# Layer-1 scratch operands of the Vector engine moved from SBUF into PSUM, with a shorter early-chunk chain

A Trainium2 kernel in raw Bass, reviewed for correctness before it was run.

## The reference

~~~python
import numpy as np
import jax
import jax.numpy as jnp
def _softmax(x, axis=-1):
    return jax.nn.softmax(x, axis=axis)
def _gelu(x):
    return jax.nn.gelu(x, approximate=True)
def _silu(x):
    return jax.nn.silu(x)
def _sigmoid(x):
    return jax.nn.sigmoid(x)
def _layernorm(x, axis=-1, eps=1e-05):
    m = jnp.mean(x, axis=axis, keepdims=True)
    v = jnp.var(x, axis=axis, keepdims=True)
    return (x - m) / jnp.sqrt(v + eps)
def _scatter_add(tgt, idx, src, axis=0):
    return tgt.at[idx].add(src)
def _segment_sum(src, seg, n):
    return jax.ops.segment_sum(src, seg, n)
kernel_name = 'mk_gnn_preln_d2_gnn_r8_0a64fb'
def setup_inputs(seed: int=0):
    np.random.seed(seed)
    _w = jnp.asarray
    def _rec_inputs():
        import jax
        import jax.numpy as jnp
        _gk = jax.random.key(seed)
        x = -0.0005121 + 1.001 * jax.random.normal(jax.random.fold_in(_gk, 1), (12500, 32), jnp.float32)
        _s = jax.random.randint(jax.random.fold_in(_gk, 2), (100000,), 0, 12500, jnp.int32)
        _d = jax.random.randint(jax.random.fold_in(_gk, 3), (100000,), 0, 12500, jnp.int32)
        _loop = jnp.arange(12500, dtype=jnp.int32)
        src = jnp.concatenate([_s, _d, _loop])
        dst = jnp.concatenate([_d, _s, _loop])
        _o = jnp.argsort(dst, stable=True)
        src = src[_o]
        dst = dst[_o]
        edge_attr_32 = 0.000216709 + 1.00012 * jax.random.normal(jax.random.fold_in(_gk, 12), (212500, 32), jnp.float32)
        edge_attr_4 = 0.000714719 + 1.00021 * jax.random.normal(jax.random.fold_in(_gk, 13), (212500, 4), jnp.float32)
        return (x, src, dst, edge_attr_32, edge_attr_4)
    x, src, dst, edge_attr_32, edge_attr_4 = _rec_inputs()
    def _L0_gnn_setup():
        import jax, jax.numpy as jnp
        import numpy as np
        N_NODES = 12500
        key = jax.random.key(seed)
        k1, k2, k3, k4 = jax.random.split(key, 4)
        features = jax.random.normal(k1, (N_NODES, 32), dtype=jnp.float32)
        src = jax.random.randint(k2, (200000,), 0, N_NODES, dtype=jnp.int64)
        dst = jax.random.randint(k3, (200000,), 0, N_NODES, dtype=jnp.int64)
        weight = jax.random.normal(k4, (32, 32), dtype=jnp.float32) * (1.0 / np.sqrt(32.0))
        bias = jnp.zeros((32,), dtype=jnp.float32)
        return {'features': features, 'src': src, 'dst': dst, 'weight': weight, 'bias': bias}
    _L0_gnn_all = _L0_gnn_setup()
    _L0_gnn_in = {k: v for k, v in _L0_gnn_all.items() if k in ('weight', 'bias')}
    del _L0_gnn_all
    def _L1_gnn_setup():
        import jax, jax.numpy as jnp
        import numpy as np
        MUL = 8
        N_NODES = 12500
        N_EDGES = 100000
        EDGE_DIM = 32
        MLP_DIM = 64
        W_NUMEL = 4 * MUL * MUL
        ALPHA = 0.25
        C110 = 1.0 / np.sqrt(3.0)
        SI_SCALE = 1.0 / np.sqrt(MUL)
        key = jax.random.key(seed)
        ks = jax.random.split(key, 10)
        node_attr = jax.random.normal(ks[0], (N_NODES, 4 * MUL), dtype=jnp.float32)
        edge_index = jax.random.randint(ks[1], (2, N_EDGES), 0, N_NODES, dtype=jnp.int64)
        edge_sh = jax.random.normal(ks[2], (N_EDGES, 4), dtype=jnp.float32)
        edge_feat = jax.random.normal(ks[3], (N_EDGES, EDGE_DIM), dtype=jnp.float32)
        W1 = jax.random.normal(ks[4], (EDGE_DIM, MLP_DIM), dtype=jnp.float32) / np.sqrt(EDGE_DIM)
        b1 = jnp.zeros((MLP_DIM,), dtype=jnp.float32)
        W2 = jax.random.normal(ks[5], (MLP_DIM, W_NUMEL), dtype=jnp.float32) / np.sqrt(MLP_DIM)
        b2 = jnp.zeros((W_NUMEL,), dtype=jnp.float32)
        si_w0 = jax.random.normal(ks[6], (MUL, MUL), dtype=jnp.float32)
        si_w1 = jax.random.normal(ks[7], (MUL, MUL), dtype=jnp.float32)
        return {'node_attr': node_attr, 'edge_index': edge_index, 'edge_sh': edge_sh, 'edge_feat': edge_feat, 'W1': W1, 'b1': b1, 'W2': W2, 'b2': b2, 'si_w0': si_w0, 'si_w1': si_w1}
    _L1_gnn_all = _L1_gnn_setup()
    _L1_gnn_in = {k: v for k, v in _L1_gnn_all.items() if k in ('W1', 'b1', 'W2', 'b2', 'si_w0', 'si_w1')}
    del _L1_gnn_all
    return {'x': x, 'src': src, 'dst': dst, 'edge_attr_32': edge_attr_32, 'edge_attr_4': edge_attr_4, 'L0_gnn_weight': _L0_gnn_in['weight'], 'L0_gnn_bias': _L0_gnn_in['bias'], 'L1_gnn_W1': _L1_gnn_in['W1'], 'L1_gnn_b1': _L1_gnn_in['b1'], 'L1_gnn_W2': _L1_gnn_in['W2'], 'L1_gnn_b2': _L1_gnn_in['b2'], 'L1_gnn_si_w0': _L1_gnn_in['si_w0'], 'L1_gnn_si_w1': _L1_gnn_in['si_w1']}
def reference(x, src, dst, edge_attr_32, edge_attr_4, L0_gnn_weight, L0_gnn_bias, L1_gnn_W1, L1_gnn_b1, L1_gnn_W2, L1_gnn_b2, L1_gnn_si_w0, L1_gnn_si_w1):
    import jax
    import jax.numpy as jnp
    def _L0_gnn_ref(features, src, dst, weight, bias):
        import jax, jax.numpy as jnp
        import numpy as np
        N_NODES = 12500
        n = features.shape[0]
        ones = jnp.ones(src.shape[0], dtype=features.dtype)
        deg_out = jax.ops.segment_sum(ones, src, num_segments=n)
        deg_in = jax.ops.segment_sum(ones, dst, num_segments=n)
        norm_src = jax.lax.rsqrt(jnp.maximum(deg_out, 1.0))
        norm_dst = jax.lax.rsqrt(jnp.maximum(deg_in, 1.0))
        h = features * norm_src[:, None]
        msgs = h[src]
        agg = jax.ops.segment_sum(msgs, dst, num_segments=n)
        agg = agg * norm_dst[:, None]
        out = agg @ weight + bias
        return jax.nn.relu(out)
    def _L1_gnn_ref(node_attr, edge_index, edge_sh, edge_feat, W1, b1, W2, b2, si_w0, si_w1):
        import jax, jax.numpy as jnp
        import numpy as np
        MUL = 8
        N_NODES = 12500
        N_EDGES = 100000
        EDGE_DIM = 32
        MLP_DIM = 64
        W_NUMEL = 4 * MUL * MUL
        ALPHA = 0.25
        C110 = 1.0 / np.sqrt(3.0)
        SI_SCALE = 1.0 / np.sqrt(MUL)
        n = node_attr.shape[0]
        e = edge_sh.shape[0]
        h = jax.nn.relu(edge_feat @ W1 + b1)
        w = (h @ W2 + b2).reshape(e, 4, MUL, MUL)
        w_000, w_011, w_101, w_110 = (w[:, 0], w[:, 1], w[:, 2], w[:, 3])
        s = node_attr[:, :MUL]
        v = node_attr[:, MUL:].reshape(n, MUL, 3)
        src, dst = (edge_index[0], edge_index[1])
        s_e = s[src]
        v_e = v[src]
        sh0 = edge_sh[:, 0]
        sh1 = edge_sh[:, 1:4]
        m0 = ALPHA * (jnp.einsum('ei,eio->eo', s_e * sh0[:, None], w_000) + C110 * jnp.einsum('eim,em,eio->eo', v_e, sh1, w_110))
        m1 = ALPHA * (jnp.einsum('ei,em,eio->eom', s_e, sh1, w_011) + jnp.einsum('eim,eio->eom', v_e * sh0[:, None, None], w_101))
        out0 = jax.ops.segment_sum(m0, dst, num_segments=n)
        out1 = jax.ops.segment_sum(m1.reshape(e, MUL * 3), dst, num_segments=n).reshape(n, MUL, 3)
        out0 = out0 + SI_SCALE * (s @ si_w0)
        out1 = out1 + SI_SCALE * jnp.einsum('nim,io->nom', v, si_w1)
        return jnp.concatenate([out0, out1.reshape(n, MUL * 3)], axis=-1)
    edge_index = jnp.stack([src, dst])
    h = jnp.maximum(_layernorm(x, axis=-1), 0.0)
    x = x + _L0_gnn_ref(h, src, dst, L0_gnn_weight, L0_gnn_bias)
    h = jnp.maximum(_layernorm(x, axis=-1), 0.0)
    x = x + _L1_gnn_ref(h, edge_index, edge_attr_4, edge_attr_32, L1_gnn_W1, L1_gnn_b1, L1_gnn_W2, L1_gnn_b2, L1_gnn_si_w0, L1_gnn_si_w1)
    return x
_drawn_inputs = setup_inputs
def setup_inputs(seed=0):
    import zlib
    import numpy as np
    out = dict(_drawn_inputs(seed))
    spreads = {'L0_gnn_bias': (0.0, 0.1), 'L1_gnn_b1': (0.0, 0.1), 'L1_gnn_b2': (0.0, 0.1)}
    factors = {}
    for name, (base, spread) in spreads.items():
        noise = np.random.default_rng([zlib.crc32(name.encode()), seed]).standard_normal(out[name].shape)
        drawn = base * np.exp(spread * noise) if base else spread * noise
        out[name] = jnp.asarray(drawn.astype(out[name].dtype))
    for name, factor in factors.items():
        out[name] = (out[name] * factor).astype(out[name].dtype)
    return out
~~~

## The kernel before

This version passed the check below.

Parts that the change does not touch are left out, as marked.

~~~python
from contextlib import ExitStack
import numpy as np
import concourse.bass as bass
from concourse import mybir
ALU = mybir.AluOpType
ACT = mybir.ActivationFunctionType
F32 = mybir.dt.float32
BF16 = mybir.dt.bfloat16
I32 = mybir.dt.int32
AX = mybir.AxisListType.X
P = 128
N_NODES, N_EDGES = 12500, 212500
FEAT, HID, MUL = 32, 64, 8
BR = 4
BLOCK = P * BR
BLOCKS = -(-N_NODES // BLOCK)
NR = BLOCKS * BR
NODES = P * NR
BR_LOG, BLOCK_LOG = BR.bit_length() - 1, BLOCK.bit_length() - 1
TILES = 8
CHUNK = TILES * P
RING = 4
CHUNKS = -(-N_EDGES // (CHUNK * RING)) * RING
ITERS = CHUNKS // RING
WIN = 68
ACC_W = NODES + WIN
EARLY = 28
EARLY_ITERS = EARLY // RING
A_ITERS = EARLY // 2
A_UNITS = A_ITERS * (RING + 2)
REG_ITERS = ITERS - EARLY_ITERS
UNITS = ((0, 0), (0, 1), (1, 0), (0, 2), (0, 3), (1, 1))
LOOK = 1
FIRST_ROWS = 2
N_PARAMS = 8 + RING
EPS = 1e-5
ALPHA, C110, SI_SCALE = 0.25, 1.0 / np.sqrt(3.0), 1.0 / np.sqrt(float(MUL))
HB = 16
QUAD = 4
QUADS = HB // QUAD
HBATCH = CHUNKS * TILES // HB
TABLE_PARTS = 5
PART_BLOCKS = BLOCKS // TABLE_PARTS
EARLY_LINKS = 6
CENTRED = 4
MID_LINKS = 24
MW = 56
GROUP = 16
GROUP_LOG = GROUP.bit_length() - 1
GROUPS = -(-NODES // (P * GROUP))
MADE = TILES - 1
M_ALL = RING * (REG_ITERS - A_ITERS)
CLEAR = ACC_W // (REG_ITERS - A_ITERS)
CLEARED = CLEAR * (REG_ITERS - A_ITERS)
def gnn_program(nc, x_rows, src_all, src_chunks, src_rows, dst_all, dst_chunks, edge_t, sh_chunks,
                w_l0, b_l0, w1, b1, w2, skip_w, sel_a, sel_b, ident_in, out):
    assert EARLY % RING == 0 and REG_ITERS > A_ITERS + 1
    assert BLOCKS % TABLE_PARTS == 0
    assert CHUNKS % (2 * HB // TILES) == 0 and CHUNKS % 2 == 0
    with ExitStack() as ctx:
        def sb(name, shape, dt=F32):
            return ctx.enter_context(nc.sbuf_tensor(name, shape, dt))
        def sem(name):
            return ctx.enter_context(nc.semaphore(name))
        table1 = nc.dram_tensor("table1", [NODES, FEAT], F32).ap()
        table2 = nc.dram_tensor("table2", [NODES, FEAT], F32).ap()
        bounds = nc.dram_tensor("bounds", [2, CHUNKS], F32).ap()
        ps = ctx.enter_context(nc.psum_tensor("ps", [P, 8, 512], F32))
        W_BANK, R_BANK, H_BANK, S_BANK = 0, 2, 4, 6
        KEY_BANK = H_BANK + 1
        acc_a = sb("acc_a", [P, ACC_W])
        acc_b = sb("acc_b", [P, ACC_W])
        x = sb("x", [P, NR, FEAT])
        xc = sb("xc", [P, NR, FEAT])
        hn = sb("hn", [P, NR, FEAT])
        stat = sb("stat", [P, 4, NR])
        norm_src = sb("norm_src", [P, NR])
        root = sb("root", [P, NR])
        dst_rel = sb("dst_rel", [P, CHUNKS * TILES])
        row_i = sb("row_i", [1, 3, CHUNKS], I32)
        mm_c = sb("mm_c", [CHUNKS // 2, 2, 2])
        iota_all = sb("iota_all", [P, P])
        part = sb("part", [P, 1])
        idx = sb("idx", [P, RING, TILES], I32)
        g = sb("g", [P, RING, TILES, FEAT + 1])
        sh = sb("sh", [P, RING, TILES, 4])
        onehot = sb("onehot", [P, 2, TILES, WIN])
        zero, one = sb("zero", [P, 1]), sb("one", [P, 1])
        dst_x = sb("dst_x", [P, TILES])
        ef = sb("ef", [P, CHUNK])
        hid = sb("hid", [P, 2, 512])
        q = sb("q", [P, 2, 2, 6, 4, MUL])
        vsh = sb("vsh", [P, TILES, MUL, 3])
        prod_a = sb("prod_a", [P, 2, TILES, 128])
# ... lines 95 to 101 left out
        b_l0_s = sb("b_l0_s", [P, FEAT])
        w1_s = sb("w1_s", [P, HID])
        b1_s = sb("b1_s", [HID, 1])
        w2_s = sb("w2_s", [P, 4 * MUL * MUL])
        sel_a_s = sb("sel_a_s", [P, FEAT])
        sel_b_s = sb("sel_b_s", [96, FEAT])
        hist = acc_b[:, :].bitcast(BF16)
        T_ALL = CHUNKS * TILES
        o = 0
        dig_p = msg_b[:, :, :, :].rearrange("p b t k -> p (b t k)").bitcast(BF16)[:, 0:T_ALL]
        dig_r, o = hist[:, o:o + T_ALL], o + T_ALL
        oh_p, o = hist[:, o:o + 2 * P * HB].rearrange("p (b q j t) -> p b q j t", b=2, q=QUADS, t=QUAD), o + 2 * P * HB
        oh_r, o = hist[:, o:o + 2 * NR * HB].rearrange("p (b q j t) -> p b q j t", b=2, q=QUADS, t=QUAD), o + 2 * NR * HB
        zero_b, o = hist[:, o:o + P], o + P
        early_at = -(-o // 2)
        early = acc_b[:, early_at:early_at + EARLY * TILES * FEAT]
        assert early_at + EARLY * TILES * FEAT <= ACC_W
        iotas = prod_a[:, :, :, :].rearrange("p b t k -> p (b t k)").bitcast(BF16)
        iota_p = iotas[:, 0:P * QUAD].rearrange("p (j t) -> p j t", t=QUAD)
        iota_r = iotas[:, P * QUAD:(P + NR) * QUAD].rearrange("p (j t) -> p j t", t=QUAD)
        dst_i, src_i, src_p, src_b, src_r = (acc_a[:, k * T_ALL:(k + 1) * T_ALL].bitcast(I32) for k in range(5))
        flat_b = prod_b[:, :, :, :, :, :].rearrange("p h g t o i -> p (h g t o i)")
        dst_c = flat_b[0:CHUNKS // 2, 0:2 * CHUNK].bitcast(I32).rearrange("q (s e) -> q s e", s=2)
        early_src = ef[:, :].bitcast(I32)
        early_digit = flat_b[:, 0:CHUNK].bitcast(I32)
        early_sel = flat_b[:, CHUNK:CHUNK + TILES * NR].rearrange("p (t r) -> p t r", r=NR)
        early_p = hid[:, :, :].rearrange("p b e -> p (b e)")
        early_r_all = msg_b[:, :, :, :].rearrange("p b t k -> p (b t k)")
        early_r = early_r_all[:, 0:TILES * NR].rearrange("p (t r) -> p t r", r=NR)
        whole = acc_b[:, T_ALL // 2:T_ALL // 2 + GROUPS * GROUP * FEAT].rearrange("p (k w) -> p k w", k=GROUPS)
        assert T_ALL // 2 + GROUPS * GROUP * FEAT <= early_at
        flat_a = prod_a[:, :, :, :].rearrange("p b t k -> p (b t k)")
        o = GROUPS * P
        source = flat_a[:, 0:o].bitcast(BF16).rearrange("p (b k e) -> p b k e", b=2, e=P)
        chosen = flat_a[:, o:o + FEAT * GROUP].rearrange("p (f b) -> p f b", b=GROUP)
        o += FEAT * GROUP
        key = ps[:, KEY_BANK, 0:P].bitcast(I32)
        keys = flat_a[:, o:o + RING * P].bitcast(I32).rearrange("p (j e) -> p j e", e=P)
        assert o + RING * P <= 2 * TILES * P
        assert (P + NR) * QUAD <= 2 * o
        PIECE = GROUPS * GROUP * FEAT // A_ITERS
        assert PIECE * A_ITERS == GROUPS * GROUP * FEAT
        after_mid = 3 * BR * FEAT
        after_split = after_mid + GROUPS * GROUP * FEAT // 2
        flat_xc = xc[:, :, :].rearrange("p r f -> p (r f)")
        split = [split_s[:, 0, :, :], split_s[:, 1, :, :],
                 flat_xc[:, after_mid:after_split].bitcast(BF16).rearrange("p (k w) -> p k w", k=GROUPS)]
        bound = flat_xc[:, after_split:after_split + 2 * CHUNKS].rearrange("p (k c) -> p k c", k=2)
        assert after_split + 2 * CHUNKS <= NR * FEAT
        low_i = acc_a[:, 5 * T_ALL:5 * T_ALL + CHUNKS].bitcast(I32)
        flat_q = q[:, :, :, :, :, :].rearrange("p b h g t i -> p (b h g t i)")
        early_g = flat_q[:, 0:TILES * (FEAT + 1)].rearrange("p (t f) -> p t f", f=FEAT + 1)
        later_w = 2 * CHUNKS
        later = early_r_all[0:1, 0:2 * later_w].rearrange("a (b c) -> a b c", b=2)
        early_norm = flat_q[:, TILES * (FEAT + 1):TILES * (FEAT + 2)]
        early_mean = flat_q[:, TILES * (FEAT + 2):TILES * (FEAT + 3)]
        early_x = flat_q[:, TILES * (FEAT + 3):TILES * (2 * FEAT + 3)].rearrange("p (t f) -> p t f", f=FEAT)
        src_loaded, dst_loaded, dstc_loaded, x_loaded, par_loaded = (
            sem(n) for n in ("src_loaded", "dst_loaded", "dstc_loaded", "x_loaded", "par_loaded"))
        bounds_done, bounds_out, bounds_in = sem("bounds_done"), sem("bounds_out"), sem("bounds_in")
        iota_done = sem("iota_done")
        hist_ready, hist_used, degrees_done = sem("hist_ready"), sem("hist_used"), sem("degrees_done")
        dve_chain = sem("dve_chain")
        zero_made = sem("zero_made")
        means_made, rows_centred, rows_squared, variances_made = (
            sem(n) for n in ("means_made", "rows_centred", "rows_squared", "variances_made"))
        params_clear = sem("params_clear")
        zero_ready, acc_a_clear, weights_scaled = sem("zero_ready"), sem("acc_a_clear"), sem("weights_scaled")
        kept = sem("kept")
        early_src_in, early_digits = sem("early_src_in"), sem("early_digits")
        early_p_ready, early_norm_psum, early_g_ready = (
            sem("early_p_ready"), sem("early_norm_psum"), sem("early_g_ready"))
        table1_ready, table1_out = sem("table1_ready"), sem("table1_out")
        table2_ready, table2_out = sem("table2_ready"), sem("table2_out")
        idx_in = [sem(f"idx_in{j}") for j in range(RING)]
        sh_in = [sem(f"sh_in{j}") for j in range(RING)]
        ef_in = [sem(f"ef_in{j}") for j in range(RING)]
        gathered = [sem(f"gathered{j}") for j in range(RING)]
        onehot1_ready, seg1_done, added1 = sem("onehot1_ready"), sem("seg1_done"), sem("added1")
        squares1_made, joined1 = sem("squares1_made"), sem("joined1")
        mid_ready = sem("mid_ready")
        keys_in = [sem(f"keys_in{j}") for j in range(RING)]
        key_ready, source_ready, rows_psum, chosen_ready, row_made = (
            sem(n) for n in ("key_ready", "source_ready", "rows_psum", "chosen_ready", "row_made"))
        whole_clear, whole_in, split_ready = sem("whole_clear"), sem("whole_in"), sem("split_ready")
# ... lines 187 to 215 left out
        def final_blocks(eng, c):
            return eng.value_load(row_i[0:1, 2, bass.ds(c, 1)], min_val=0, max_val=BLOCKS - 1)
        def next_block(eng, done, final, finish):
            with eng.If(final > eng.snap(done, min_val=0, max_val=BLOCKS)):
# ... lines 220 to 232 left out
        def block_rows(dram, b):
            return by_block(dram)[:, bass.ds(b, 1), :, :].rearrange("p b r f -> p (b r) f")
        def block_columns(tile, b):
            return tile[:, bass.ds(b * BR, BR), :]
        assert BLOCK <= CHUNK and 2 * BLOCK <= NR * FEAT
        staged1 = ef[0:FEAT + 1, 0:BLOCK]
        flat_hn = hn[:, :, :].rearrange("p r f -> p (r f)")
        staged2 = [flat_hn[:, 0:BLOCK], flat_hn[0:96, BLOCK:2 * BLOCK]]
        mid_ps = ps[:, W_BANK, 0:BR * (FEAT + 1)].rearrange("p (r f) -> p r f", f=FEAT + 1)
        fin_ps = ps[:, S_BANK, 256:256 + BR * FEAT].rearrange("p (r f) -> p r f", f=FEAT)
        GATH = 16 * TILES
        def taken(alone):
# ... lines 245 to 252 left out
        def number(i, j):
            return RING * i + (j - RING * A_ITERS)
        w_ps = [ps[:, W_BANK + 2 * b:W_BANK + 2 * b + 2, :].rearrange("p b (u w) -> p (b u) w", w=256)
                for b in range(2)]
        block = ctx.enter_context(nc.Block())
        @block.sync
        def _(sp):
# ... lines 260 to 281 left out
            def load_key(c, j):
                row = src_rows[c:c + 1, MADE * P:] if isinstance(c, int) else src_rows[bass.ds(c, 1), MADE * P:]
                sp.dma_start(keys[:, j, :], row.to_broadcast([P, P])).then_inc(keys_in[j], 16)
            def load1(i, alone):
# ... lines 286 to 291 left out
            def load_from(dram, c):
                return dram[c] if isinstance(c, int) else dram[bass.ds(c, 1)].rearrange("a p k -> (a p) k")
            with sp.Fori(0, EARLY_ITERS - 1) as i:
                load0(i)
            sp.dma_start(early_src, src_rows[0:1, :].to_broadcast([P, CHUNK])).then_inc(early_src_in, 16)
            load0(EARLY_ITERS - 1)
            sp.wait_ge(bounds_done, 2)
# ... lines 299 to 344 left out
        def _(pool):
            pool.iota(iota_all[:, :], [[1, P]], base=0, channel_multiplier=0,
                      allow_small_or_imprecise_dtypes=True).then_inc(iota_done, 1)
            pool.iota(part[:, :], [[1, 1]], base=0, channel_multiplier=1,
                      allow_small_or_imprecise_dtypes=True).then_inc(iota_done, 1)
            def gather(i, table, iteration, free, tiles=TILES):
                for j in range(RING):
# ... lines 352 to 354 left out
                    for t in range(tiles):
                        pool.indirect_dma_start(
                            out=g[:, j, t, 0:FEAT], out_offset=None, in_=table,
                            in_offset=bass.IndirectOffsetOnAxis(ap=idx[:, j, t:t + 1], axis=0),
                        ).then_inc(gathered[j], 16)
            def kept_four_before(c, j):
# ... lines 361 to 382 left out
        def _(act):
# ... lines 384 to 429 left out
            def next_sources(e):
                act.wait_ge(early_digits, e + 1)
                row = src_rows[e + 1:e + 2, :] if isinstance(e, int) else src_rows[bass.ds(e + 1, 1), :]
                act.dma_start(early_src, row.to_broadcast([P, CHUNK])).then_inc(early_src_in, 16)
            def distances(c, b):
                for t in range(TILES):
# ... lines 436 to 709 left out
        def _(dve):
# ... lines 711 to 725 left out
            def rsqrt(v, y, link=link, number=None):
# ... lines 727 to 733 left out
                link(dve.reciprocal(y, root[:, 0:n]))
                link(dve.tensor_tensor(t, y, y, ALU.mult))
                link(dve.tensor_tensor(t, t, v, ALU.mult))
                link(dve.tensor_scalar(t, t, -0.5, 1.5, ALU.mult, ALU.add))
                link(dve.tensor_tensor(y, y, t, ALU.mult))
            def centre(x, xc, hn, link=link, number=None):
                n = x.shape[1]
                total, v = stat[:, 0, 0:n], stat[:, 1, 0:n]
                link(dve.tensor_reduce(total, x, AX, ALU.add))
                link(dve.tensor_scalar(v, total, -1.0 / FEAT, None, ALU.mult))
                link(dve.tensor_tensor(xc, x, v[:, :, None].to_broadcast([P, n, FEAT]), ALU.add))
                link(dve.tensor_tensor(hn, xc, xc, ALU.mult))
                link(dve.tensor_reduce(total, hn, AX, ALU.add))
                link(dve.tensor_scalar(v, total, 1.0 / FEAT, EPS, ALU.mult, ALU.add))
                rsqrt(v, stat[:, 2, 0:n], link, number)
            dve.memset(zero[:, :], 0.0).then_inc(zero_made, 1)
# ... lines 750 to 752 left out
            link(dve.memset(g[:, :, :, FEAT:FEAT + 1], 1.0))
            dve.wait_ge(iota_done, 2)
            for iota, m in ((iota_p, P), (iota_r, NR)):
                link(dve.tensor_copy(iota, iota_all[:, 0:m, None].to_broadcast([P, m, QUAD])))
            dve.wait_ge(src_loaded, 16)
            link(dve.tensor_scalar(src_p, src_i, BR_LOG, P - 1, ALU.logical_shift_right, ALU.bitwise_and))
# ... lines 759 to 765 left out
            for k in range(GROUPS):
                link(dve.tensor_scalar(first[:, k:k + 1], part[:, :], float(P * k), None, ALU.add))
            link(dve.tensor_copy(dig_p, src_p))
            link(dve.tensor_copy(dig_r, src_r))
            def count(i):
                for b in range(2):
                    n = 2 * i + b
                    wait(dve, hist_used, n - 1)
                    for iota, dig, oh, m in ((iota_p, dig_p, oh_p, P), (iota_r, dig_r, oh_r, NR)):
                        for k in range(QUADS):
                            ins = dve.tensor_tensor(
                                oh[:, b, k, :, :], iota,
                                dig[:, None, bass.ds(n * HB + k * QUAD, QUAD)].to_broadcast([P, m, QUAD]),
                                ALU.is_equal)
                    ins.then_inc(hist_ready, 1)
# ... lines 781 to 784 left out
            dve.wait_ge(variances_made, 1)
            link(dve.scalar_tensor_tensor(out=stat[:, 1, :], in0=ps[:, H_BANK, 0:NR], scalar=1.0, in1=stat[:, 3, :],
                                          op0=ALU.max, op1=ALU.mult))
            rsqrt(stat[:, 1, :], norm_src[:, :])
            for k in range(TABLE_PARTS):
                part_r = slice(k * PART_BLOCKS * BR, (k + 1) * PART_BLOCKS * BR)
                dve.scalar_tensor_tensor(
                    out=hn[:, part_r, :], in0=xc[:, part_r, :], scalar=0.0,
                    in1=norm_src[:, part_r, None].to_broadcast([P, PART_BLOCKS * BR, FEAT]),
                    op0=ALU.max, op1=ALU.mult).then_inc(table1_ready, 1)
            dve.memset(whole[:, GROUPS - 1, :], 0.0).then_inc(whole_clear, 1)
            dve.wait_ge(dstc_loaded, 16)
            dve.tensor_reduce(mm_c[:, 0, :], dst_c, AX, ALU.min).then_inc(bounds_done, 1)
            dve.tensor_reduce(mm_c[:, 1, :], dst_c, AX, ALU.max).then_inc(bounds_done, 1)
            dve.wait_ge(dst_loaded, 16)
            link(dve.tensor_copy(dst_rel[:, :], dst_i))
# ... lines 801 to 818 left out
            def make_onehot(c, b, done):
                dve.tensor_tensor(onehot[:, b, :, :], iota_all[:, None, 0:WIN].to_broadcast([P, TILES, WIN]),
                                  dst_rel[:, bass.ds(c * TILES, TILES)][:, :, None].to_broadcast([P, TILES, WIN]),
                                  ALU.is_equal).then_inc(done, 1)
            def add_sums(at, b, layer, done):
# ... lines 824 to 827 left out
                for acc, m, col in parts:
                    here = acc[0:m, bass.ds(at, WIN)]
                    ins = dve.tensor_tensor(here, here, ps[0:m, S_BANK + b, col:col + WIN], ALU.add)
                ins.then_inc(done, 1)
            def bounds_of(c):
                return (dve.value_load(row_i[0:1, 0, bass.ds(c, 1)], min_val=0, max_val=NODES - 1),
                        dve.value_load(row_i[0:1, 1, bass.ds(c, 1)], min_val=0, max_val=NODES))
            def wait_sums(layer):
                dve.reg_add(sums[layer], sums[layer], 1)
                dve.wait_ge((seg1_done, seg2_done)[layer], dve.snap(sums[layer]))
            def more_windows(c, b, base, span, layer):
                with dve.If(span > WIN - 1):
                    dve.reg_add(copied, copied, 1)
                    dve.tensor_copy(dst_x[:, :], dst_rel[:, bass.ds(c * TILES, TILES)]).then_inc(x_copied, 1)
                    with dve.Fori(WIN, span + 1, WIN) as off:
                        dve.wait_ge(x_copied, dve.snap(copied))
                        dve.reg_add(extra, extra, 1)
                        n = dve.snap(extra)
                        dve.tensor_scalar(dst_x[:, :], dst_x[:, :], -float(WIN), None, ALU.add).then_inc(x_shifted, 1)
                        dve.wait_ge(x_shifted, n)
                        dve.tensor_tensor(onehot[:, b, :, :], iota_all[:, None, 0:WIN].to_broadcast([P, TILES, WIN]),
                                          dst_x[:, :, None].to_broadcast([P, TILES, WIN]),
                                          ALU.is_equal).then_inc(opened[layer], 1)
# ... lines 851 to 854 left out
            def make_source(m, j, b, load):
# ... lines 856 to 858 left out
                wait(dve, source_ready, m)
                dve.tensor_scalar(key, keys[:, j, :], GROUP_LOG, None, ALU.logical_shift_right).then_inc(key_ready, 1)
                dve.wait_ge(key_ready, m + 1)
                for k in range(0, GROUPS, 2):
                    n = min(2, GROUPS - k)
                    ins = dve.tensor_tensor(source[:, b, k:k + n, :], key[:, None, :].to_broadcast([P, n, P]),
                                            first[:, k:k + n, None].to_broadcast([P, n, P]), ALU.is_equal)
                ins.then_inc(source_ready, 1)
            def choose(m, c, j, b):
                if isinstance(m, int) and m >= M_ALL:
                    return
                dve.wait_ge(rows_psum, m + 1)
                dve.scalar_tensor_tensor(
                    out=chosen.rearrange("p f b -> p b f"),
                    in0=iota_all[:, 0:GROUP, None].to_broadcast([P, GROUP, FEAT]), scalar=low[:, bass.ds(c, 1)],
                    in1=ps[:, R_BANK + b, :].rearrange("p (b f) -> p b f", f=FEAT),
                    op0=ALU.is_equal, op1=ALU.mult).then_inc(chosen_ready, 1)
                dve.wait_ge(chosen_ready, m + 1)
                dve.tensor_reduce(g[:, j, MADE, 0:FEAT], chosen, AX, ALU.add).then_inc(row_made, 1)
            def next_rows(i, j):
                m = number(i, j)
                i1, j1 = i + (j + 1) // RING, (j + 1) % RING
                i2, j2 = i + (j + 2) // RING, (j + 2) % RING
                make_source(m + 2, j2, j % 2, i2 - A_ITERS)
                choose(m + 1, RING * i1 + (EARLY + j1), j1, (j + 1) % 2)
            def early_onehots(e):
                dve.wait_ge(early_src_in, 16 * (e + 1))
                dve.tensor_scalar(early_digit, early_src, BR_LOG, P - 1, ALU.logical_shift_right,
                                  ALU.bitwise_and).then_inc(early_digits, 1)
                dve.wait_ge(early_digits, e + 1)
                dve.tensor_scalar(early_p, early_digit, part[:, 0:1], None,
                                  ALU.is_equal).then_inc(early_p_ready, 1)
                dve.tensor_tensor(early_r, iota_all[:, None, 0:NR].to_broadcast([P, TILES, NR]),
                                  dig_r[:, bass.ds(e * TILES, TILES)][:, :, None].to_broadcast([P, TILES, NR]),
                                  ALU.is_equal).then_inc(early_r_ready, 1)
                dve.wait_ge(kept, EARLY)
                dve.tensor_copy(early_x, early[:, bass.ds(e * (TILES * FEAT), TILES * FEAT)].rearrange(
                    "p (t f) -> p t f", f=FEAT)).then_inc(early_chain, 1)
                dve.wait_ge(early_chain, EARLY_LINKS * e + 1)
                dve.tensor_reduce(early_mean, early_x, AX, ALU.add).then_inc(early_chain, 1)
                dve.wait_ge(early_chain, EARLY_LINKS * e + 2)
                dve.tensor_scalar(early_mean, early_mean, -1.0 / FEAT, None, ALU.mult).then_inc(early_chain, 1)
                dve.wait_ge(early_chain, EARLY_LINKS * e + 3)
                dve.tensor_tensor(early_x, early_x, early_mean[:, :, None].to_broadcast([P, TILES, FEAT]),
                                  ALU.add).then_inc(early_chain, 1)
            def early_rows(e):
                dve.wait_ge(early_norm_psum, e + 1)
                dve.wait_ge(early_r_ready, e + 1)
                for b in range(2):
                    half = slice(4 * b, 4 * b + 4)
                    ins = dve.tensor_tensor(early_sel[:, half, :], early_r[:, half, :],
                                            ps[:, W_BANK + b, 0:4 * NR].rearrange("p (t r) -> p t r", r=NR), ALU.mult)
                ins.then_inc(early_chain, 1)
                dve.wait_ge(early_chain, EARLY_LINKS * e + 5)
                dve.tensor_reduce(early_norm, early_sel, AX, ALU.add).then_inc(early_chain, 1)
                dve.wait_ge(early_chain, EARLY_LINKS * e + 6)
                dve.scalar_tensor_tensor(
                    out=early_g[:, :, 0:FEAT],
                    in0=early_x,
                    scalar=0.0, in1=early_norm[:, :, None].to_broadcast([P, TILES, FEAT]),
                    op0=ALU.max, op1=ALU.mult).then_inc(early_g_ready, 1)
            def take(n, c, b):
                base, span = bounds_of(c)
                wait_sums(0)
                wait(dve, added1, n)
                add_sums(base, b, 0, added1)
                more_windows(c, b, base, span, 0)
                dve.sem_inc(opened[0], 1)
                dve.sem_inc(joined1, 1)
            def split_piece(n):
                here = slice(n * PIECE, (n + 1) * PIECE) if isinstance(n, int) else bass.ds(n * PIECE, PIECE)
                full, high, middle, rest = (t.rearrange("p k w -> p (k w)")[:, here] for t in (whole, *split))
                dve.tensor_copy(high, full).then_inc(split_chain, 1)
                dve.wait_ge(split_chain, 3 * n + 1)
                dve.tensor_tensor(full, full, high, ALU.subtract).then_inc(split_chain, 1)
                dve.wait_ge(split_chain, 3 * n + 2)
                dve.sem_inc(split_step, 1)
                dve.tensor_copy(middle, full).then_inc(split_chain, 1)
                dve.wait_ge(split_chain, 3 * n + 3)
                ins = dve.tensor_tensor(rest, full, middle, ALU.subtract)
# ... lines 939 to 954 left out
            def alone(i):
                for j in range(RING):
# ... lines 957 to 961 left out
                    if j == LOOK:
# ... lines 963 to 966 left out
                        next_block(dve, blocks1, final, block_of_sums)
            early_r_ready, early_chain = sem("early_r_ready"), sem("early_chain")
            blocks1 = counter(dve, "dve_blocks1")
            def mid_block(b):
                step = [0]
                def link(ins):
                    step[0] += 1
                    ins.then_inc(mid_chain, 1)
                    dve.wait_ge(mid_chain, b * MID_LINKS + step[0])
                dve.tensor_copy(staged1, acc_a[0:FEAT + 1, bass.ds(b * BLOCK, BLOCK)]).then_inc(mid_go, 1)
                x_b, hn_b = block_columns(x, b), block_columns(hn, b)
                xc_b, new_x, squares = (xc[:, k * BR:(k + 1) * BR, :] for k in range(3))
                v, y = stat[:, 1, 0:BR], stat[:, 3, 0:BR]
                dve.wait_ge(mid_ready, b + 1)
                link(dve.tensor_scalar(v, mid_ps[:, :, FEAT], 1.0, None, ALU.max))
                rsqrt(v, y, link, 2 * b + 2)
                link(dve.tensor_tensor(xc_b, mid_ps[:, :, 0:FEAT], y[:, :, None].to_broadcast([P, BR, FEAT]), ALU.mult))
                link(dve.tensor_tensor(xc_b, xc_b, b_l0_s[:, None, :].to_broadcast([P, BR, FEAT]), ALU.add))
                dve.scalar_tensor_tensor(out=new_x, in0=xc_b, scalar=0.0, in1=x_b, op0=ALU.max, op1=ALU.add)
                link(dve.scalar_tensor_tensor(out=x_b, in0=xc_b, scalar=0.0, in1=x_b, op0=ALU.max, op1=ALU.add))
                centre(new_x, xc_b, squares, link, 2 * b + 3)
                y = stat[:, 2, 0:BR, None].to_broadcast([P, BR, MUL])
                link(dve.scalar_tensor_tensor(out=hn_b[:, :, 0:MUL], in0=xc_b[:, :, 0:MUL], scalar=0.0, in1=y,
                                              op0=ALU.max, op1=ALU.mult))
                for m in range(3):
                    link(dve.scalar_tensor_tensor(
                        out=hn_b[:, :, MUL + MUL * m:MUL + MUL * m + MUL], in0=xc_b[:, :, MUL + m:FEAT:3],
                        scalar=0.0, in1=y, op0=ALU.max, op1=ALU.mult))
                dve.sem_inc(table2_ready, 1)
                assert step[0] == MID_LINKS, step[0]
            make_onehot(EARLY, 0, onehot1_ready)
            beside_early(0)
            dve.wait_ge(table1_out, 16 * TABLE_PARTS)
            dve.wait_ge(whole_in, 32)
            split_piece(0)
            with dve.Fori(1, A_ITERS - 1) as i:
                beside_early(i)
                split_piece(i)
            split_piece(A_ITERS - 1)
            beside_early(A_ITERS - 1, True)
            dve.wait_ge(par_loaded, 16 * N_PARAMS)
            with dve.Fori(A_ITERS, REG_ITERS - 1) as i:
                alone(i)
            alone(REG_ITERS - 1)
            dve.wait_ge(added1, CHUNKS)
            other_blocks(dve, blocks1, mid_block)
            link(dve.tensor_scalar(w2_s[:, 0:64], w2_s[:, 0:64], float(ALPHA * C110), None, ALU.mult))
            link(dve.tensor_scalar(w2_s[:, 64:256], w2_s[:, 64:256], float(ALPHA), None, ALU.mult))
            dve.tensor_scalar(sel_b_s[64:96, :], sel_b_s[64:96, :], float(SI_SCALE), None,
                              ALU.mult).then_inc(weights_scaled, 1)
            def d_coefs(i, j):
                c = RING * i + j
                b = j % 2
                dve.wait_ge(coefs_ready, c + 1)
                dve.tensor_tensor(vsh[:, :, :, :], g[:, j, :, MUL:FEAT].rearrange("p t (m i) -> p t i m", m=3),
                                  sh[:, j, :, None, 1:4].to_broadcast([P, TILES, MUL, 3]),
                                  ALU.mult).then_inc(vsh_ready, 1)
                dve.wait_ge(vsh_ready, c + 1)
                dve.tensor_reduce(q[:, b, :, 0, :, :], vsh[:, :, :, :].rearrange("p (h t) i m -> p h t i m", h=2),
                                  AX, ALU.add).then_inc(d_ready, 1)
            def products(c, j, h):
                k = 2 * c + h
# ... lines 1029 to 1033 left out
                dve.tensor_tensor(
                    here[:, 0:3, :, :, :].rearrange("p m t o i -> p m t (o i)"),
                    w[:, None, :, 128:192].to_broadcast([P, 3, 4, MUL * MUL]),
                    qt[:, 2:5, :, None, :].to_broadcast([P, 3, 4, MUL, MUL]), ALU.mult)
                dve.tensor_tensor(
                    here[:, 3, :, :, :],
                    w[:, :, 192:256].rearrange("p t (o i) -> p t o i", i=MUL),
                    qt[:, 5, :, None, :].to_broadcast([P, 4, MUL, MUL]), ALU.mult).then_inc(prodb_ready, 1)
                if h == 0:
                    dve.wait_ge(d_ready, c + 1)
                dve.tensor_tensor(
                    prod_a[:, b, 4 * h:4 * h + 4, :].rearrange("p t (g i o) -> p g t i o", g=2, o=MUL),
                    w[:, :, 0:128].rearrange("p t (g i o) -> p g t i o", g=2, o=MUL),
                    qt[:, 0:2, :, :, None].to_broadcast([P, 2, 4, MUL, MUL]), ALU.mult).then_inc(weights_used, 1)
                dve.wait_ge(prodb_ready, k + 1)
                dve.tensor_reduce(
                    msg_b[:, b, 4 * h:4 * h + 4, 0:32].rearrange("p t (g o) -> p g t o", o=MUL),
                    here, AX, ALU.add).then_inc(reduced, 1)
            def finish_messages(c, j):
                b = j % 2
                dve.wait_ge(reduced, 2 * c + 2)
                dve.tensor_tensor(
                    msg_b[:, b, :, 32:56].rearrange("p t (m o) -> p t m o", m=3),
                    msg_b[:, b, :, None, 24:32].to_broadcast([P, TILES, 3, MUL]),
                    sh[:, j, :, 1:4, None].to_broadcast([P, TILES, 3, MUL]), ALU.mult).then_inc(messages_ready, 1)
            def join_sums(c, b, base, span):
                wait_sums(1)
# ... lines 1061 to 1090 left out
            def stage(b):
                dve.tensor_copy(staged2[0], acc_a[:, bass.ds(b * BLOCK, BLOCK)])
                dve.tensor_copy(staged2[1], acc_b[0:96, bass.ds(b * BLOCK, BLOCK)]).then_inc(fin_go, 1)
            def out_block(b):
                dve.wait_ge(fin_ready, b + 1)
                dve.tensor_tensor(block_columns(xc, b), block_columns(x, b), fin_ps, ALU.add).then_inc(out_ready, 1)
            d_coefs(0, 0)
            products(0, 0, 0)
# ... lines 1099 to 1116 left out
def kernel(x, src, dst, edge_attr_32, edge_attr_4, L0_gnn_weight, L0_gnn_bias, L1_gnn_W1, L1_gnn_b1,
           L1_gnn_W2, L1_gnn_b2, L1_gnn_si_w0, L1_gnn_si_w1):
    import concourse.bacc as bacc
    from concourse.bass_utils import run_bass_kernel_spmd
    edges = CHUNKS * CHUNK
    pad = edges - N_EDGES
    xn = np.pad(np.asarray(x), ((0, NODES - N_NODES), (0, 0)))
    s = np.pad(np.asarray(src), (0, pad), constant_values=NODES - 1)
    d = np.pad(np.asarray(dst), (0, pad), constant_values=N_NODES)
    ea = np.pad(np.asarray(edge_attr_32), ((0, pad), (0, 0))).reshape(CHUNKS, CHUNK, FEAT).transpose(0, 2, 1)
    e4 = np.pad(np.asarray(edge_attr_4), ((0, pad), (0, 0))).reshape(CHUNKS, TILES, P, 4).transpose(0, 2, 1, 3)
    w0 = np.zeros((FEAT + 1, FEAT + 1), np.float32)
# ... lines 1129 to 1140 left out
    arrays = {
        "x_rows": xn,
        "src_all": s.reshape(CHUNKS * TILES, P).T,
        "src_chunks": s.reshape(CHUNKS, TILES, P).transpose(0, 2, 1),
        "src_rows": s.reshape(CHUNKS, CHUNK),
        "dst_all": d.reshape(CHUNKS * TILES, P).T,
        "dst_chunks": d.reshape(CHUNKS, CHUNK),
        "edge_t": ea.reshape(CHUNKS, FEAT, 2, CHUNK // 2).transpose(0, 2, 1, 3).reshape(CHUNKS, 2 * FEAT, CHUNK // 2),
        "sh_chunks": e4.reshape(CHUNKS, P, TILES * 4),
        "w_l0": w0,
# ... lines 1151 to 1161 left out
    aps = {k: nc.dram_tensor(k, v.shape, mybir.dt.from_np(v.dtype), kind="ExternalInput").ap()
           for k, v in arrays.items()}
    out = nc.dram_tensor("out", (NODES, FEAT), F32, kind="ExternalOutput").ap()
# ... lines 1165 to 1168 left out
~~~

## The change

The early-chunk path should make less use of the SBUF read and write ports that the Vector engine shares with GpSimd, whose cores write the gather descriptors. The node digits, a row iota, the per-edge mean and the per-edge norm therefore move into PSUM, so that most of these Vector instructions have at most one SBUF tensor input. The digits take both H banks, so the key of the row selection moves to free columns beside the segment sums. The copy of the kept rows is dropped: the mean and the centring read the kept rows directly, and the chain has five links instead of six.

~~~diff
--- before.py
+++ after.py
@@ -40,9 +40,9 @@
 QUADS = HB // QUAD
 HBATCH = CHUNKS * TILES // HB
 TABLE_PARTS = 5
 PART_BLOCKS = BLOCKS // TABLE_PARTS
-EARLY_LINKS = 6
+EARLY_LINKS = 5
 CENTRED = 4
 MID_LINKS = 24
 MW = 56
 GROUP = 16
@@ -66,9 +66,9 @@
         table2 = nc.dram_tensor("table2", [NODES, FEAT], F32).ap()
         bounds = nc.dram_tensor("bounds", [2, CHUNKS], F32).ap()
         ps = ctx.enter_context(nc.psum_tensor("ps", [P, 8, 512], F32))
         W_BANK, R_BANK, H_BANK, S_BANK = 0, 2, 4, 6
-        KEY_BANK = H_BANK + 1
+        KEY_BANK = S_BANK + 1
         acc_a = sb("acc_a", [P, ACC_W])
         acc_b = sb("acc_b", [P, ACC_W])
         x = sb("x", [P, NR, FEAT])
         xc = sb("xc", [P, NR, FEAT])
@@ -122,9 +122,9 @@
         dst_i, src_i, src_p, src_b, src_r = (acc_a[:, k * T_ALL:(k + 1) * T_ALL].bitcast(I32) for k in range(5))
         flat_b = prod_b[:, :, :, :, :, :].rearrange("p h g t o i -> p (h g t o i)")
         dst_c = flat_b[0:CHUNKS // 2, 0:2 * CHUNK].bitcast(I32).rearrange("q (s e) -> q s e", s=2)
         early_src = ef[:, :].bitcast(I32)
-        early_digit = flat_b[:, 0:CHUNK].bitcast(I32)
+        early_digit = ps[:, H_BANK:H_BANK + 2, :].rearrange("p b e -> p (b e)").bitcast(I32)
         early_sel = flat_b[:, CHUNK:CHUNK + TILES * NR].rearrange("p (t r) -> p t r", r=NR)
         early_p = hid[:, :, :].rearrange("p b e -> p (b e)")
         early_r_all = msg_b[:, :, :, :].rearrange("p b t k -> p (b t k)")
         early_r = early_r_all[:, 0:TILES * NR].rearrange("p (t r) -> p t r", r=NR)
@@ -134,9 +134,10 @@
         o = GROUPS * P
         source = flat_a[:, 0:o].bitcast(BF16).rearrange("p (b k e) -> p b k e", b=2, e=P)
         chosen = flat_a[:, o:o + FEAT * GROUP].rearrange("p (f b) -> p f b", b=GROUP)
         o += FEAT * GROUP
-        key = ps[:, KEY_BANK, 0:P].bitcast(I32)
+        key = ps[:, KEY_BANK, P:2 * P].bitcast(I32)
+        iota_r_ps = ps[:, S_BANK, P:P + NR]
         keys = flat_a[:, o:o + RING * P].bitcast(I32).rearrange("p (j e) -> p j e", e=P)
         assert o + RING * P <= 2 * TILES * P
         assert (P + NR) * QUAD <= 2 * o
         PIECE = GROUPS * GROUP * FEAT // A_ITERS
@@ -152,15 +153,15 @@
         flat_q = q[:, :, :, :, :, :].rearrange("p b h g t i -> p (b h g t i)")
         early_g = flat_q[:, 0:TILES * (FEAT + 1)].rearrange("p (t f) -> p t f", f=FEAT + 1)
         later_w = 2 * CHUNKS
         later = early_r_all[0:1, 0:2 * later_w].rearrange("a (b c) -> a b c", b=2)
-        early_norm = flat_q[:, TILES * (FEAT + 1):TILES * (FEAT + 2)]
-        early_mean = flat_q[:, TILES * (FEAT + 2):TILES * (FEAT + 3)]
+        early_norm = ps[:, S_BANK + 1, 2 * P:2 * P + TILES]
+        early_mean = ps[:, S_BANK + 1, 2 * P + TILES:2 * P + 2 * TILES]
         early_x = flat_q[:, TILES * (FEAT + 3):TILES * (2 * FEAT + 3)].rearrange("p (t f) -> p t f", f=FEAT)
         src_loaded, dst_loaded, dstc_loaded, x_loaded, par_loaded = (
             sem(n) for n in ("src_loaded", "dst_loaded", "dstc_loaded", "x_loaded", "par_loaded"))
         bounds_done, bounds_out, bounds_in = sem("bounds_done"), sem("bounds_out"), sem("bounds_in")
-        iota_done = sem("iota_done")
+        iota_done, iota_moved = sem("iota_done"), sem("iota_moved")
         hist_ready, hist_used, degrees_done = sem("hist_ready"), sem("hist_used"), sem("degrees_done")
         dve_chain = sem("dve_chain")
         zero_made = sem("zero_made")
         means_made, rows_centred, rows_squared, variances_made = (
@@ -887,20 +888,18 @@
                                   ALU.bitwise_and).then_inc(early_digits, 1)
                 dve.wait_ge(early_digits, e + 1)
                 dve.tensor_scalar(early_p, early_digit, part[:, 0:1], None,
                                   ALU.is_equal).then_inc(early_p_ready, 1)
-                dve.tensor_tensor(early_r, iota_all[:, None, 0:NR].to_broadcast([P, TILES, NR]),
+                dve.tensor_tensor(early_r, iota_r_ps[:, None, :].to_broadcast([P, TILES, NR]),
                                   dig_r[:, bass.ds(e * TILES, TILES)][:, :, None].to_broadcast([P, TILES, NR]),
                                   ALU.is_equal).then_inc(early_r_ready, 1)
                 dve.wait_ge(kept, EARLY)
-                dve.tensor_copy(early_x, early[:, bass.ds(e * (TILES * FEAT), TILES * FEAT)].rearrange(
-                    "p (t f) -> p t f", f=FEAT)).then_inc(early_chain, 1)
+                kept_rows = early[:, bass.ds(e * (TILES * FEAT), TILES * FEAT)].rearrange("p (t f) -> p t f", f=FEAT)
+                dve.tensor_reduce(early_mean, kept_rows, AX, ALU.add).then_inc(early_chain, 1)
                 dve.wait_ge(early_chain, EARLY_LINKS * e + 1)
-                dve.tensor_reduce(early_mean, early_x, AX, ALU.add).then_inc(early_chain, 1)
+                dve.tensor_scalar(early_mean, early_mean, -1.0 / FEAT, None, ALU.mult).then_inc(early_chain, 1)
                 dve.wait_ge(early_chain, EARLY_LINKS * e + 2)
-                dve.tensor_scalar(early_mean, early_mean, -1.0 / FEAT, None, ALU.mult).then_inc(early_chain, 1)
-                dve.wait_ge(early_chain, EARLY_LINKS * e + 3)
-                dve.tensor_tensor(early_x, early_x, early_mean[:, :, None].to_broadcast([P, TILES, FEAT]),
+                dve.tensor_tensor(early_x, kept_rows, early_mean[:, :, None].to_broadcast([P, TILES, FEAT]),
                                   ALU.add).then_inc(early_chain, 1)
             def early_rows(e):
                 dve.wait_ge(early_norm_psum, e + 1)
                 dve.wait_ge(early_r_ready, e + 1)
@@ -908,11 +907,11 @@
                     half = slice(4 * b, 4 * b + 4)
                     ins = dve.tensor_tensor(early_sel[:, half, :], early_r[:, half, :],
                                             ps[:, W_BANK + b, 0:4 * NR].rearrange("p (t r) -> p t r", r=NR), ALU.mult)
                 ins.then_inc(early_chain, 1)
+                dve.wait_ge(early_chain, EARLY_LINKS * e + 4)
+                dve.tensor_reduce(early_norm, early_sel, AX, ALU.add).then_inc(early_chain, 1)
                 dve.wait_ge(early_chain, EARLY_LINKS * e + 5)
-                dve.tensor_reduce(early_norm, early_sel, AX, ALU.add).then_inc(early_chain, 1)
-                dve.wait_ge(early_chain, EARLY_LINKS * e + 6)
                 dve.scalar_tensor_tensor(
                     out=early_g[:, :, 0:FEAT],
                     in0=early_x,
                     scalar=0.0, in1=early_norm[:, :, None].to_broadcast([P, TILES, FEAT]),
@@ -993,8 +992,10 @@
                         out=hn_b[:, :, MUL + MUL * m:MUL + MUL * m + MUL], in0=xc_b[:, :, MUL + m:FEAT:3],
                         scalar=0.0, in1=y, op0=ALU.max, op1=ALU.mult))
                 dve.sem_inc(table2_ready, 1)
                 assert step[0] == MID_LINKS, step[0]
+            dve.tensor_copy(iota_r_ps, iota_all[:, 0:NR]).then_inc(iota_moved, 1)
+            dve.wait_ge(iota_moved, 1)
             make_onehot(EARLY, 0, onehot1_ready)
             beside_early(0)
             dve.wait_ge(table1_out, 16 * TABLE_PARTS)
             dve.wait_ge(whole_in, 32)
~~~

## The check

The check is the build for the chip, then a run in the instruction-level simulator with its race detector on. The run must end, and the outputs must be finite and agree with the reference within bounds. The ways it can end:

A. it passes
B. a data race: two accesses to the same memory (SBUF, PSUM or DRAM) that nothing orders, a PSUM bank conflict among them
C. a semaphore race: a wait that different increments can meet, or an increment or clear that is not ordered with a wait and can change what the wait sees
D. deadlock or hang: instructions wait on each other for ever, whether the build finds the cycle, the simulator stops, or the run times out
E. NaN or inf turns up in an output or on the way
F. wrong values: finite, but they differ from the reference by more than the check allows
G. a read of memory that was never written or still holds another tile's data, or an access out of bounds
H. the build refuses the kernel: no space, an operand or instruction that the hardware rules do not allow, or a check of the builder such as low-precision accumulation
I. the chip stops the program with an error

## The review, before the run

**Highest risk: PSUM banks shared with the segment sums.** PE writes the layer-1 sums to `S_BANK + b`, banks 6 and 7, and DVE reads them in `add_sums` as `ps[0:m, S_BANK + b, col:col + WIN]`. Before the change nothing else in this phase visibly used those banks, and `key` had bank 5 to itself. Now three kinds of scratch live there:
- `iota_r_ps` is bank 6, columns 128–227. It is read in every `early_onehots`.
- `key` is bank 7, columns 128–255. It is written and then read by up to four compares in every `make_source`.
- `early_mean` and `early_norm` are bank 7, columns 256–271.

The columns are disjoint from a 68-wide window at column 0, so no bytes collide if layer 1 has `col` 0. That line is not shown. The Trainium skill's page "PSUM — Partial Sum Buffer" makes the bank and 32-partition quadrant the unit of conflict, even for disjoint columns. The sums cover 33 partitions, so quadrants 0 and 1. The scratch covers all 128 partitions, so the quadrants overlap.

What would order them? Among the gates of a sum are its one-hot, its gather (for a chunk that is not early), `added1` and `opened[0]`, and DVE learns of its end only in `wait_sums`. One-hots are made a unit ahead: `make_onehot(EARLY, 0, onehot1_ready)` precedes the loop. Between that one-hot and `take`, PE may be summing the current unit.

`next_rows` prepares source m+2 and row m+1 beside the current sum. For odd `j` that sum is in bank 7, and so is `key`, which is fixed and does not follow parity. `key_ready` and `source_ready` order DVE with itself and hand `source` to PE. Neither holds back the current sum until the `key` work for source m+2 is done.

The early path is worse. `UNITS` puts early work at positions 2 and 5, of opposite parity, and one `early_onehots` touches both bank 6 (`iota_r_ps`) and bank 7 (`early_mean`). Whichever sum is open, one access falls in its bank. This would be safe only if PE's sums in those banks were ordered with these accesses, and no visible wait orders them. The bodies of `beside_early` and `alone` are not shown, so the exact position is inferred.

**H banks.** `early_digit` is 1024 int32, exactly banks 4 and 5. The degree counts in `ps[:, H_BANK, 0:NR]` are read by DVE earlier in program order. `key` has left bank 5. Layer-2 hidden sums come after the mid phase. This looks safe.

**Chain counts.** Each early chunk increments `early_chain` for the reduce (1), scale (2), centre (3), last multiply (4) and norm reduce (5). The waits are 5e+1, 5e+2, 5e+4 and 5e+5, and `EARLY_LINKS` is 5. Over 28 chunks the total is 140. All increments are on DVE. Safe.

**Reads of `early`.** `kept_rows` is read twice, after `wait_ge(kept, EARLY)`. `early_x` is complete before its use because the wait on link 5 covers link 3. Safe.

**`iota_moved`.** There is one increment and one wait, before the first layer-1 one-hot is announced, so no sum is running during the copy. A later `first_mm` clears bits and not data, so the iota survives in columns the sums do not write.

**Operand rules.** All new PSUM writes are fp32 or int32. No instruction has two PSUM tensor inputs: `early_r` pairs PSUM with `dig_r`, centring pairs `kept_rows` with `early_mean`, and the final product pairs `early_x` with `early_norm`. GpSimd and DMA do not visibly touch the moved buffers.

**Numerics.** The sum, scale and add are the same, without the copy. Digits and iota values are exact.

**Least trust:** `key = ps[:, KEY_BANK, P:2 * P]` with `KEY_BANK = S_BANK + 1`, together with `iota_r_ps` and `early_mean`, against PE's sums in banks 6 and 7. If the detector compares bytes only, this version passes.

A 0.33, B 0.55, C 0.02, D 0.02, E 0.01, F 0.03, G 0.01, H 0.02, I 0.01

Forecast: B.

## The result

The version failed with a data race.

~~~text
PsumBankConflict: PSUM bank conflict (core 0): PE WRITE(ps) and the earlier DVE WRITE(ps) both use PSUM bank 7, partitions 0-31, and nothing orders them: the earlier instruction is DVE instruction #892 and engine PE is only synchronized with DVE instructions through #890. Two engines may not access one 2048-byte PSUM bank within the same 32-partition quadrant at the same time, reads included and whether or not their bytes overlap (here partitions 0-127 on DVE and 0-32 on PE): the bank is one single-ported RAM per partition and the hardware does not arbitrate. On trn2 the NEFF runs to completion and NRT reports TRAINIUM_NC_ERROR_TYPE_PSUM_COLLISION (NRT_EXEC_COMPLETED_WITH_ERR, code 1004), a colliding read can return corrupted data and a colliding Activation or DVE write is mostly dropped; measured for every pairing of a PE write, an Activation read or write and a DVE read or write in one block, clean across quadrants and across banks. Order the two with a semaphore wait, or put them on different banks. (neuron-cc's scheduler fences such pairs, in a pass concourse does not run; Tile serializes the accesses to each PSUM bank.)
Prior Instruction I-6284 : DVE TensorReduce wait:S[kept]>=28 out=[dt.float32@ps_set+3848:[[4096, 128], [1, 8]]] in=[dt.float32@acc_b_set+4544:[[12868, 128], [32, 8], [1, 32]]] op=AluOpType.add axis=AxisListType.X  update:S[early_chain]++1
Current Instruction I-3706 :  PE Matmult wait:S[opened0]>=R[PE_PE_pe_windows0_snap_3703] out=[dt.float32@ps_set+3584:[[4096, 33], [1, 68]]] in=[dt.float32@onehot_set+544:[[1088, 128], [1, 68]], dt.float32@g_set+264:[[1056, 128], [1, 33]]] start_tensor_calc=True stop_tensor_calc=False tile_size=(128, 64) tile_position=(0, 0) 
~~~

## The repair

A later version passed the same check. Against the failing version:

~~~diff
--- before.py
+++ after.py
@@ -61,19 +61,19 @@
         def sb(name, shape, dt=F32):
             return ctx.enter_context(nc.sbuf_tensor(name, shape, dt))
         def sem(name):
             return ctx.enter_context(nc.semaphore(name))
         table1 = nc.dram_tensor("table1", [NODES, FEAT], F32).ap()
         table2 = nc.dram_tensor("table2", [NODES, FEAT], F32).ap()
         bounds = nc.dram_tensor("bounds", [2, CHUNKS], F32).ap()
         ps = ctx.enter_context(nc.psum_tensor("ps", [P, 8, 512], F32))
         W_BANK, R_BANK, H_BANK, S_BANK = 0, 2, 4, 6
-        KEY_BANK = S_BANK + 1
+        KEY_BANK = H_BANK + 1
         acc_a = sb("acc_a", [P, ACC_W])
         acc_b = sb("acc_b", [P, ACC_W])
         x = sb("x", [P, NR, FEAT])
         xc = sb("xc", [P, NR, FEAT])
         hn = sb("hn", [P, NR, FEAT])
         stat = sb("stat", [P, 4, NR])
         norm_src = sb("norm_src", [P, NR])
         root = sb("root", [P, NR])
         dst_rel = sb("dst_rel", [P, CHUNKS * TILES])
@@ -117,51 +117,51 @@
         early = acc_b[:, early_at:early_at + EARLY * TILES * FEAT]
         assert early_at + EARLY * TILES * FEAT <= ACC_W
         iotas = prod_a[:, :, :, :].rearrange("p b t k -> p (b t k)").bitcast(BF16)
         iota_p = iotas[:, 0:P * QUAD].rearrange("p (j t) -> p j t", t=QUAD)
         iota_r = iotas[:, P * QUAD:(P + NR) * QUAD].rearrange("p (j t) -> p j t", t=QUAD)
         dst_i, src_i, src_p, src_b, src_r = (acc_a[:, k * T_ALL:(k + 1) * T_ALL].bitcast(I32) for k in range(5))
         flat_b = prod_b[:, :, :, :, :, :].rearrange("p h g t o i -> p (h g t o i)")
         dst_c = flat_b[0:CHUNKS // 2, 0:2 * CHUNK].bitcast(I32).rearrange("q (s e) -> q s e", s=2)
         early_src = ef[:, :].bitcast(I32)
-        early_digit = ps[:, H_BANK:H_BANK + 2, :].rearrange("p b e -> p (b e)").bitcast(I32)
+        early_digit = ps[:, W_BANK:W_BANK + 2, :].rearrange("p b e -> p (b e)").bitcast(I32)
         early_sel = flat_b[:, CHUNK:CHUNK + TILES * NR].rearrange("p (t r) -> p t r", r=NR)
         early_p = hid[:, :, :].rearrange("p b e -> p (b e)")
         early_r_all = msg_b[:, :, :, :].rearrange("p b t k -> p (b t k)")
         early_r = early_r_all[:, 0:TILES * NR].rearrange("p (t r) -> p t r", r=NR)
         whole = acc_b[:, T_ALL // 2:T_ALL // 2 + GROUPS * GROUP * FEAT].rearrange("p (k w) -> p k w", k=GROUPS)
         assert T_ALL // 2 + GROUPS * GROUP * FEAT <= early_at
         flat_a = prod_a[:, :, :, :].rearrange("p b t k -> p (b t k)")
         o = GROUPS * P
         source = flat_a[:, 0:o].bitcast(BF16).rearrange("p (b k e) -> p b k e", b=2, e=P)
         chosen = flat_a[:, o:o + FEAT * GROUP].rearrange("p (f b) -> p f b", b=GROUP)
         o += FEAT * GROUP
-        key = ps[:, KEY_BANK, P:2 * P].bitcast(I32)
-        iota_r_ps = ps[:, S_BANK, P:P + NR]
+        key = ps[:, KEY_BANK, 0:P].bitcast(I32)
+        iota_r_ps = ps[:, KEY_BANK, P:P + NR]
         keys = flat_a[:, o:o + RING * P].bitcast(I32).rearrange("p (j e) -> p j e", e=P)
         assert o + RING * P <= 2 * TILES * P
         assert (P + NR) * QUAD <= 2 * o
         PIECE = GROUPS * GROUP * FEAT // A_ITERS
         assert PIECE * A_ITERS == GROUPS * GROUP * FEAT
         after_mid = 3 * BR * FEAT
         after_split = after_mid + GROUPS * GROUP * FEAT // 2
         flat_xc = xc[:, :, :].rearrange("p r f -> p (r f)")
         split = [split_s[:, 0, :, :], split_s[:, 1, :, :],
                  flat_xc[:, after_mid:after_split].bitcast(BF16).rearrange("p (k w) -> p k w", k=GROUPS)]
         bound = flat_xc[:, after_split:after_split + 2 * CHUNKS].rearrange("p (k c) -> p k c", k=2)
         assert after_split + 2 * CHUNKS <= NR * FEAT
         low_i = acc_a[:, 5 * T_ALL:5 * T_ALL + CHUNKS].bitcast(I32)
         flat_q = q[:, :, :, :, :, :].rearrange("p b h g t i -> p (b h g t i)")
         early_g = flat_q[:, 0:TILES * (FEAT + 1)].rearrange("p (t f) -> p t f", f=FEAT + 1)
         later_w = 2 * CHUNKS
         later = early_r_all[0:1, 0:2 * later_w].rearrange("a (b c) -> a b c", b=2)
-        early_norm = ps[:, S_BANK + 1, 2 * P:2 * P + TILES]
-        early_mean = ps[:, S_BANK + 1, 2 * P + TILES:2 * P + 2 * TILES]
+        early_norm = ps[:, KEY_BANK, 2 * P:2 * P + TILES]
+        early_mean = ps[:, KEY_BANK, 2 * P + TILES:2 * P + 2 * TILES]
         early_x = flat_q[:, TILES * (FEAT + 3):TILES * (2 * FEAT + 3)].rearrange("p (t f) -> p t f", f=FEAT)
         src_loaded, dst_loaded, dstc_loaded, x_loaded, par_loaded = (
             sem(n) for n in ("src_loaded", "dst_loaded", "dstc_loaded", "x_loaded", "par_loaded"))
         bounds_done, bounds_out, bounds_in = sem("bounds_done"), sem("bounds_out"), sem("bounds_in")
         iota_done, iota_moved = sem("iota_done"), sem("iota_moved")
         hist_ready, hist_used, degrees_done = sem("hist_ready"), sem("hist_used"), sem("degrees_done")
         dve_chain = sem("dve_chain")
         zero_made = sem("zero_made")
         means_made, rows_centred, rows_squared, variances_made = (
~~~

## Which parts matter

Each of these was run through the same check:

- the repair without its part at lines 126 to 126 (from `early_digit = ps[:, H_BANK:H_BANK + 2, :].rearrange("p b e -> p (b e)"`) of the failing version: failed with a data race ("RaceCondition: Single-core race (core 0) / WRITE(ps) without proper synchronization with prior op READ(ps) which is DVE instruction #890, but this WRITE is only synchronized with DVE instructions through #889. / Prior Instruction I-6281 : DVE TensorScalarPtr wait:S[early_digits]>=1 out=[dt.float32@hid_set:[[1024, 128], [1, 1024]]] in=[dt.int32@ps_set+2048:[[4096, 128], [1, 1024]], dt.float32@part_set:[[1, 128], [1, 1]]] op0=AluOpType.is_equal reverse0=False op1=AluOpType.bypass reverse1=False apply_transpose=False is_tensor_scalar_addr=False is_scalar_te")
- the repair without its part at lines 138 to 139 (from `key = ps[:, KEY_BANK, P:2 * P].bitcast(I32)`) of the failing version: failed with a data race ("PsumBankConflict: PSUM bank conflict (core 0): PE WRITE(ps) and the earlier DVE READ(ps) both use PSUM bank 6, partitions 0-31, and nothing orders them: the earlier instruction is DVE instruction #904 and engine PE is only synchronized with DVE instructions through #903. Two engines may not access one 2048-byte PSUM bank within the same 32-partition quadrant at the same time, reads included and whether or not their bytes overlap (here partitions 0-127 on DVE and 0-32 on PE): the bank is one single-ported RAM per partition and the hardware does not arbitr")
- only the part of the repair at lines 70 to 70 (from `KEY_BANK = S_BANK + 1`) of the failing version: failed with a data race, as before
- only the part of the repair at lines 126 to 126 (from `early_digit = ps[:, H_BANK:H_BANK + 2, :].rearrange("p b e -> p (b e)"`) of the failing version: failed with a data race, as before
- only the part of the repair at lines 138 to 139 (from `key = ps[:, KEY_BANK, P:2 * P].bitcast(I32)`) of the failing version: failed with a data race, as before
- only the part of the repair at lines 157 to 158 (from `early_norm = ps[:, S_BANK + 1, 2 * P:2 * P + TILES]`) of the failing version: failed with a data race, as before

## Why

**The fault.** Three lines place Vector scratch in the banks that hold the layer-1 sums: `iota_r_ps = ps[:, S_BANK, P:P + NR]`, `early_norm = ps[:, S_BANK + 1, ...]` and `early_mean = ps[:, S_BANK + 1, ...]`. `key` joins them through `KEY_BANK = S_BANK + 1`. The columns are disjoint from the sums, but a bank and quadrant is the unit of conflict.

**The arithmetic.** Each partition of `ps` has 4096 elements, 512 to a bank.
- The DVE output `ps_set+3848` is 7·512 + 264, which is the first column of `early_mean` (`2 * P + TILES`).
- Its input `acc_b_set+4544` equals `early_at` (9088 / 2), so this is chunk e = 0 of `early_onehots`.
- The matmul output `ps_set+3584` is bank 7, column 0. It reads `onehot_set+544`, which is buffer 1 (8·68), and `g_set+264`, which is ring slot 1 (8·33).

**The order of events.** One part run identifies DVE #890 as the compare that writes `early_p` and carries `early_p_ready`. After it in code order come the `early_r` compare and then the mean reduce, #892. PE is synchronized through #890 only. It may therefore start the slot-1 sum in bank 7 while #892 writes there. The visible code waits on `early_chain` only on DVE, and by the report nothing has passed #892 to PE before this matmul. Before the change `early_mean` was in SBUF and no such pair existed.

**What the repair does.** It gathers `key`, `iota_r_ps`, `early_norm` and `early_mean` in bank 5, at columns 0–127, 128–227, 256–263 and 264–271. `key` had bank 5 in the version that passed. Lines 70 and 157–158 together take the reported write away from the sums. Lines 157–158 alone change no address, because `KEY_BANK` still equals `S_BANK + 1`. Line 70 alone leaves `early_mean` in bank 7. Both runs failed as before. Leaving out 70, or 157–158, from the full repair was not run.

Lines 138–139 are needed too. Without them a DVE read over partitions 0–127 conflicts in bank 6. `iota_r_ps` is the scratch that remains there, so that read is very probably the `early_r` compare.

Line 126 is needed for another reason. Without it the digits fill banks 4 and 5, over the scratch that has moved into bank 5. The report is of a write not ordered after the digit read #890 and synchronized with DVE only through #889. The cut-off text does not print the writer. The reduce into `early_mean` fits: its bytes now lie inside the digits, and DVE's own wait on `early_digits` reaches only #889. This is a byte overlap created by the half repair. It does not show that the H banks were unsafe in the failing version.

In the W banks the digits seem to follow an existing hand-over: DVE signals `early_p_ready`, PE makes the norms there, and DVE waits on `early_norm_psum`. The PE side is left out. The full version passed.

**Cure or silence.** It is a cure: the scratch no longer shares a bank with an open sum.

**Unrelated.** `EARLY_LINKS = 5`, the direct use of `kept_rows` and `iota_moved` stay in the version that passed.

**Not settled.** No run shows `key` or `early_norm` in conflict by itself. The PE program is left out, so how its wait on `opened0` places that matmul is not shown. Keeping the digits in the H banks with the scratch in some other free bank was not run.

## On a chip

Yes, if the two accesses overlap in time: the tool message and the Trainium skill's page "PSUM — Partial Sum Buffer" both say that the hardware does not arbitrate, raises a collision (status 1004) and mostly drops a colliding Vector write. The means of an early chunk could then be wrong, and in the bank 6 pair the row iota could be read wrongly. How often they overlap on a chip is not shown.

## The review in hindsight

The review was right in letter and cause. Two steps decided it. It took bank and quadrant as the unit of conflict instead of stopping at disjoint columns. It then argued that one `early_onehots` touches both sum banks, so "Whichever sum is open, one access falls in its bank". The runs bear this out: the first report is the write of `early_mean` in bank 7, and with only `iota_r_ps` left beside the sums the report is a read in bank 6.

One small flaw is the ranking. The closing line puts `key` first as the place of least trust, though the body had called the early path worse, and no run shows `key` in conflict. The order inside `early_onehots` pointed to `early_mean`: `early_p_ready` is raised two Vector instructions before the mean is written, and `early_chain` is awaited only by DVE in the visible code.

The H-bank verdict, "This looks safe", is not contradicted. The failure of the repair without line 126 fits the scratch moved into bank 5, though the writer is not printed.

## What to carry to other kernels

When scratch moves from SBUF into free columns of a PSUM bank, list every engine that uses that bank and quadrant in the same phase; disjoint columns do not separate them. A semaphore raised part-way through an engine's sequence says nothing of the instructions after the one that raises it, so an access to a shared bank after the last increment that the other engine waits on before its own access is not ordered ahead of that access by it. Look first for a bank that one engine alone uses in that phase, or one already handed over by a wait in each direction; then check that each new access lies inside that phase or between those waits, and that scratch gathered there does not overlap other tiles in bytes with nothing to order the uses.
